# A change to a kernel

A Trainium2 kernel in Tile for eight cores. Each change is traced through the code before it is run; then its result is given, and at the end why.

## The inputs

From the reference program:

~~~python
kernel_name = 'mk_seq_postln_d1_jaxref_r4_da0119'
~~~

The reference program's inputs, by name, type and shape, before any split over the cores:

~~~text
L0_attn_x: bfloat16 [8, 512, 256]
L0_attn_sf_w: bfloat16 [256, 256]
L0_attn_sf_b: bfloat16 [256]
L0_attn_mask: bfloat16 [256, 256]
L0_attn_wq: bfloat16 [256, 256]
L0_attn_bq: bfloat16 [256]
L0_attn_wk: bfloat16 [256, 256]
L0_attn_bk: bfloat16 [256]
L0_attn_wv: bfloat16 [256, 256]
L0_attn_bv: bfloat16 [256]
L0_attn_wo: bfloat16 [256, 256]
L0_attn_bo: bfloat16 [256]
L0_attn_ff1_w: bfloat16 [1024, 256]
L0_attn_ff1_b: bfloat16 [1024]
L0_attn_ff2_w: bfloat16 [256, 1024]
L0_attn_ff2_b: bfloat16 [256]
L0_attn_g1: bfloat16 [256]
L0_attn_b1: bfloat16 [256]
L0_attn_g2: bfloat16 [256]
L0_attn_b2: bfloat16 [256]
L0_attn_g3: bfloat16 [256]
L0_attn_b3: bfloat16 [256]
L0_ffn_centroids: bfloat16 [8, 256]
L0_ffn_ln_g: bfloat16 [8, 256]
L0_ffn_ln_b: bfloat16 [8, 256]
L0_ffn_w1: bfloat16 [8, 1024, 256]
L0_ffn_b1: bfloat16 [8, 1024]
L0_ffn_w2: bfloat16 [8, 256, 1024]
L0_ffn_b2: bfloat16 [8, 256]
~~~

## The kernel

This version passes the check below.

~~~python
import numpy as np
import concourse.bass as bass
from concourse import mybir
from concourse.libnrt import PhysicalAddress, get_dma_mask_from_physical, logical_to_physical_core_id
F32 = mybir.dt.float32
BF = mybir.dt.bfloat16
F16 = mybir.dt.float16
ALU = mybir.AluOpType
ACTF = mybir.ActivationFunctionType
AX = mybir.AxisListType
ALL = ("core_a", "core_b", "hbm")
GROUPS = [list(range(8))]
CAP = 128
SP = 256
def input_shard_spec():
    return {
        "L0_attn_x": (ALL, None, None),
        "L0_attn_ff1_w": (ALL, None),
        "L0_attn_ff2_w": (None, ALL),
        "L0_ffn_w1": (ALL, None, None),
        "L0_ffn_w2": (ALL, None, None),
        "L0_ffn_ln_g": (ALL, None),
        "L0_ffn_ln_b": (ALL, None),
        "L0_ffn_b1": (ALL, None),
    }
def kernel(tc, ins, outs):
    nc = tc.nc
    I = {k.replace("L0_attn_", "").replace("L0_ffn_", "e_"): v[:] for k, v in ins.items()}
    out = outs[0]
    with (
        tc.sbuf_pool(name="keep", bufs=1) as kp,
        tc.sbuf_pool(name="work", bufs=2) as wk,
        tc.psum_pool(name="ps", bufs=1) as ps,
        tc.manual_schedule(engines={mybir.EngineType.PE, mybir.EngineType.DVE, mybir.EngineType.Activation}),
    ):
        ring = [list(range(8)), 0]
        by_dve, by_act, no_one = [[0, 1, 2], 0], [[3, 4, 5, 6], 0], [[7], 0]
        def set_ring(ids):
            ring[0], ring[1] = ids, 0
        def bank(shape, dt, name, ring=ring):
            b = ring[0][ring[1] % len(ring[0])]
            ring[1] += 1
            return ps.tile(shape, dt, name=name, tag="b%d" % b)
        xb = kp.tile([128, 4, 256], BF, name="xb")
        xsrc = I["x"][0].rearrange("(t p) f -> p t f", p=128)
        def load_nat(name, eng):
            t = kp.tile([128, 2, 256], BF, name="n_" + name)
            eng.dma_start(out=t[:], in_=I[name].rearrange("(o p) i -> p o i", p=128))
            return t
        def load_vecs(tile_, names, eng):
            r0 = 0
            for n in names:
                src = I[n]
                src = src.rearrange("(r f) -> r f", f=128) if len(src.shape) == 1 else src.rearrange("e (r f) -> (e r) f", f=128)
                k = src.shape[0]
                eng.dma_start(out=tile_[r0:r0 + k, :], in_=src)
                r0 += k
        zrow = kp.tile([1, 512], BF, name="zrow")
        nc.gpsimd.memset(zrow[:], 0.0)
        ident = kp.tile([128, 128], BF, name="ident")
        nc.gpsimd.memset(ident[:], 0.0)
        nc.gpsimd.affine_select(out=ident[:], in_=ident[:], pattern=[[-1, 128]], compare_op=ALU.not_equal,
                                fill=1.0, base=0, channel_multiplier=1)
        vr0 = kp.tile([4, 128], BF, name="vr0")
        load_vecs(vr0, ["g1", "b1"], nc.scalar)
        nc.sync.dma_start(out=xb[:, 0:2], in_=xsrc[:, 0:2])
        nc.sync.dma_start(out=xb[:, 2:4], in_=xsrc[:, 2:4])
        tc.keep_in_program_order(nc.scalar.preload_act_table(ACTF.Sqrt))
        rowb = kp.tile([1, 2, 256], BF, name="rowb")
        nc.sync.dma_start(out=rowb[:, 0, :], in_=I["sf_b"].unsqueeze(0))
        row2 = kp.tile([2, 1, 256], BF, name="row2")
        sfw_n = load_nat("sf_w", nc.sync)
        msk_n = load_nat("mask", nc.sync)
        wq_n = load_nat("wq", nc.sync)
        wk_n = load_nat("wk", nc.sync)
        wv_n = load_nat("wv", nc.sync)
        eps_t = kp.tile([128, 1], F32, name="eps_t")
        nc.gpsimd.memset(eps_t[:], 1e-5)
        ones1 = kp.tile([2, 128], BF, name="ones1")
        nc.gpsimd.memset(ones1[:], 1.0)
        vrA = kp.tile([8, 128], BF, name="vrA")
        load_vecs(vrA, ["g2", "b2", "bq", "bk"], nc.gpsimd)
        ARR = np.zeros((128, 16), np.float32)
        p = np.arange(128)
        ARR[:, 0] = ((p // 16) % 2 == 0)
        ARR[:, 1] = ((p // 16) % 2 == 1)
        for e in range(8):
            ARR[:, 2 + e] = e * SP + p
        cst_d = nc.inline_tensor(ARR)
        cst = kp.tile([128, 16], F32, name="cst")
        nc.gpsimd.dma_start(out=cst[:], in_=cst_d[:])
        vrB = kp.tile([24, 128], BF, name="vrB")
        load_vecs(vrB, ["e_ln_g", "e_ln_b", "e_b1", "g3", "b3", "ff1_b"], nc.gpsimd)
        w1_n = kp.tile([128, 8, 256], BF, name="w1_n", tag="A")
        nc.sync.dma_start(out=w1_n[:], in_=I["e_w1"][0].rearrange("(c p) d -> p c d", p=128))
        w2_n = kp.tile([128, 2, 1024], BF, name="w2_n", tag="B")
        nc.sync.dma_start(out=w2_n[:], in_=I["e_w2"][0].rearrange("(o p) f -> p o f", p=128))
        ff1_n = kp.tile([128, 256], BF, name="ff1_n")
        nc.sync.dma_start(out=ff1_n[:], in_=I["ff1_w"])
        ff2_n = kp.tile([128, 2, 128], BF, name="ff2_n")
        nc.sync.dma_start(out=ff2_n[:], in_=I["ff2_w"].rearrange("(o p) i -> p o i", p=128))
        nc.sync.dma_start(out=rowb[:, 1, :], in_=I["bv"].unsqueeze(0))
        wo_n = load_nat("wo", nc.sync)
        nc.sync.dma_start(out=row2[0:1, 0, :], in_=I["sf_b"].unsqueeze(0))
        nc.sync.dma_start(out=row2[1:2, 0, :], in_=I["bo"].unsqueeze(0))
        f2_bc = kp.tile([128, 256], BF, name="f2_bc")
        nc.sync.dma_start(out=f2_bc[:], in_=I["ff2_b"].unsqueeze(0).broadcast_to([128, 256]))
        cen_n = kp.tile([8, 256], BF, name="cen_n")
        nc.sync.dma_start(out=cen_n[:], in_=I["e_centroids"])
        eb2 = kp.tile([8, 256], BF, name="eb2")
        nc.sync.dma_start(out=eb2[:], in_=I["e_b2"])
        caus = kp.tile([128, 128], BF, name="caus")
        nc.gpsimd.memset(caus[:], 1.0)
        nc.gpsimd.affine_select(out=caus[:], in_=caus[:], pattern=[[1, 128]], compare_op=ALU.is_ge,
                                fill=0.0, base=0, channel_multiplier=-1)
        va = kp.tile([128, 4, 16, 32], BF, name="va")
        nc.gpsimd.memset(va[:, :, :, 17:32], 0.0)
        nc.gpsimd.memset(va[:, :, :, 16:17], 1.0)
        act_copy, dve_copy = nc.scalar.copy, nc.vector.tensor_copy
        def warm(n, ring=ring):
            if n:
                junk = bank([128, 4, 128], F32, "junk", ring)
                for _ in range(n):
                    nc.tensor.matmul(junk[:], lhsT=ident[:], rhs=ident[:].unsqueeze(1).broadcast_to([128, 4, 128]),
                                     start=True, stop=True)
        def ln_stats(src_of, name):
            mv = wk.tile([128, 2, 2], F32, name="mv_" + name, bufs=2)
            sts = []
            for i in range(2):
                st = wk.tile([128, 6], F32, name="st", bufs=4)
                nc.vector.bn_stats(out=st[:], in_=src_of(i))
                sts.append(st)
            for i in range(2):
                nc.vector.bn_aggr(out=mv[:, i, :], in_=sts[i][:])
            return mv
        def ln_sd(mv, name):
            sd = wk.tile([128, 2], F32, name="sd_" + name, bufs=2)
            nc.scalar.activation(out=sd[:], in_=mv[:, :, 1], func=ACTF.Sqrt, bias=eps_t[:], scale=1.0)
            return sd
        def ln_apply(src_of, mv, sd, name):
            rs = wk.tile([128, 2], F32, name="rs_" + name, bufs=2)
            nc.vector.reciprocal(out=rs[:], in_=sd[:])
            xhs = []
            for i in range(2):
                xh = wk.tile([128, 256], BF, name="xh", bufs=4)
                nc.vector.tensor_scalar(out=xh[:], in0=src_of(i), scalar1=mv[:, i, 0:1], scalar2=rs[:, i:i + 1],
                                        op0=ALU.subtract, op1=ALU.mult)
                xhs.append(xh)
            return xhs
        def pair_T(xhs, dst, h, g, b, dve=True):
            trs = [bank([128, 256], BF, "tr") for _ in range(2)]
            for k in range(2):
                for i in range(2):
                    nc.tensor.transpose(out=trs[k][:, i * 128:(i + 1) * 128], in_=xhs[i][:, k * 128:(k + 1) * 128],
                                        identity=ident[:])
            def evac():
                for k in range(2):
                    d = dst[:, k, h * 256:(h + 1) * 256]
                    if k and dve:
                        nc.vector.tensor_scalar(out=d, in0=trs[k][:], scalar1=g(k), scalar2=b(k), op0=ALU.mult, op1=ALU.add)
                    else:
                        nc.scalar.activation(out=d, in_=trs[k][:], func=ACTF.Identity, scale=g(k), bias=b(k))
            return evac
        def weight_T(nat, ring=ring):
            tr = bank([128, 2, 256], BF, "trw", ring)
            for k in range(2):
                for o in range(2):
                    nc.tensor.transpose(out=tr[:, k, o * 128:(o + 1) * 128], in_=nat[:, o, k * 128:(k + 1) * 128],
                                        identity=ident[:])
            return tr
        def weight_out(tr, name, copy):
            wt = kp.tile([128, 2, 256], BF, name="t_" + name)
            copy(out=wt[:], in_=tr[:])
            return wt
        def vec_T(rows, n, ring=ring):
            tr = bank([128, n], BF, "trv", ring)
            nc.tensor.transpose(out=tr[:], in_=rows[:], identity=ident[0:n, 0:n])
            return tr
        def vec_out(tr, n, name):
            c = kp.tile([128, n], F32, name=name)
            nc.vector.tensor_copy(out=c[:], in_=tr[:])
            return c
        def bias_bank(brow, name, ring=ring):
            acc = bank([128, 2, 256], F32, name, ring)
            nc.tensor.matmul(acc[:], lhsT=ones1[0:1], rhs=rowb[:, brow:brow + 1, :].broadcast_to([1, 2, 256]),
                             start=True, stop=True)
            return acc
        def add_mm(dst, lhsT, rhs):
            nc.tensor.matmul(dst, lhsT=lhsT, rhs=rhs, start=False, stop=True, skip_group_check=True)
        lnT = kp.tile([128, 2, 512], BF, name="ln1T", tag="lnT_a")
        xp = lambda h: (lambda i: xb[:, 2 * h + i])
        accs1 = [ps.tile([128, 2, 256], F32, name="acc1", tag="b%d" % b) for b in (7, 6)]
        x1p = lambda h: (lambda i: accs1[h][:, i, :])
        set_ring([0, 1, 2, 3, 4, 5])
        for h in range(2):
            nc.tensor.matmul(accs1[h][:].rearrange("p t f -> p (t f)"), lhsT=zrow[:, 0:128], rhs=zrow[:], start=True, stop=True)
        for h in range(2):
            for i in range(2):
                add_mm(accs1[h][:, i, :], ident[:], xb[:, 2 * h + i, :])
        mv0 = ln_stats(xp(0), "a0")
        mv1 = ln_stats(xp(1), "a1")
        sd0, sd1 = ln_sd(mv0, "a0"), ln_sd(mv1, "a1")
        xh0 = ln_apply(xp(0), mv0, sd0, "a0")
        trv0 = vec_T(vr0, 4)
        for h in range(2):
            add_mm(accs1[h][:], ones1[0:1], rowb[:, 0:1, :].broadcast_to([1, 2, 256]))
        g1c, b1c = (lambda k: c0[:, k:k + 1]), (lambda k: c0[:, 2 + k:3 + k])
        ev0 = pair_T(xh0, lnT, 0, g1c, b1c, dve=False)
        c0 = vec_out(trv0, 4, "c0")
        W_n = kp.tile([128, 2, 256], BF, name="W_n")
        nc.vector.tensor_tensor(out=W_n[:], in0=sfw_n[:], in1=msk_n[:], op=ALU.mult)
        xh1 = ln_apply(xp(1), mv1, sd1, "a1")
        trs = weight_T(W_n)
        sfT = weight_out(trs, "sf", dve_copy)
        ev1 = pair_T(xh1, lnT, 1, g1c, b1c)
        ev0()
        ev1()
        def sf_mm(h, accs1=accs1):
            for i in range(2):
                t = 2 * h + i
                for k in range(2):
                    add_mm(accs1[h][:, i, :], lnT[:, k, t * 128:(t + 1) * 128], sfT[:, k, :])
        sf_mm(0)
        mv0 = ln_stats(x1p(0), "b0")
        sf_mm(1)
        sd0 = ln_sd(mv0, "b0")
        mv1 = ln_stats(x1p(1), "b1")
        trq = weight_T(wq_n)
        wqT = weight_out(trq, "wq", act_copy)
        xh0 = ln_apply(x1p(0), mv0, sd0, "b0")
        trA = vec_T(vrA, 8)
        trk = weight_T(wk_n)
        sd1 = ln_sd(mv1, "b1")
        wkT = weight_out(trk, "wk", act_copy)
        wvT = weight_out(weight_T(wv_n), "wv", act_copy)
        warm(2)
        cA = vec_out(trA, 8, "cA")
        xh1 = ln_apply(x1p(1), mv1, sd1, "b1")
        q4b = kp.tile([128, 2], F32, name="q4b")
        nc.vector.tensor_scalar(out=q4b[:], in0=cA[:, 4:6], scalar1=0.25, scalar2=None, op0=ALU.mult)
        kb1 = kp.tile([128, 2], F32, name="kb1")
        nc.vector.tensor_scalar(out=kb1[:], in0=cA[:, 6:8], scalar1=cst[:, 1:2], scalar2=None, op0=ALU.mult)
        ln2T = kp.tile([128, 2, 512], BF, name="ln2T", tag="lnT_b")
        g2c, b2c = (lambda k: cA[:, k:k + 1]), (lambda k: cA[:, 2 + k:3 + k])
        WL = 4096 + 16
        wp = kp.tile([128, WL], BF, name="wp", tag="D")
        w1t = kp.tile([128, 2, 1024], BF, name="w1t", tag="H")
        def w1_T(k, ring=ring):
            trb = bank([128, 1024], BF, "trb", ring)
            for c in range(8):
                nc.tensor.transpose(out=trb[:, c * 128:(c + 1) * 128], in_=w1_n[:, c, k * 128:(k + 1) * 128],
                                    identity=ident[:])
            return trb
        def w1_block(k, ring, copy):
            trb = w1_T(k, ring)
            copy(out=w1t[:, k, :], in_=trb[:])
        def w2_T(h, ring=ring):
            trb = bank([128, 1024], BF, "trb2", ring)
            for cc in range(4):
                for o in range(2):
                    c = 4 * h + cc
                    nc.tensor.transpose(out=trb[:, cc * 256 + o * 128:cc * 256 + (o + 1) * 128],
                                        in_=w2_n[:, o, c * 128:(c + 1) * 128], identity=ident[:])
            return trb
        def w2_block(h, ring, copy):
            trb = w2_T(h, ring)
            copy(out=wp[:, 2048 + h * 1024:2048 + (h + 1) * 1024], in_=trb[:])
        pair_T(xh0, ln2T, 0, g2c, b2c, dve=False)()
        ev1 = pair_T(xh1, ln2T, 1, g2c, b2c)
        set_ring([0, 1, 3])
        tb0 = w1_T(0)
        ev1()
        dve_copy(out=w1t[:, 0, :], in_=tb0[:])
        ffp = kp.tile([128, 512], BF, name="ffp")
        def ff_block():
            trf = bank([128, 512], BF, "trf", by_dve)
            for k in range(2):
                nc.tensor.transpose(out=trf[:, k * 128:(k + 1) * 128], in_=ff1_n[:, k * 128:(k + 1) * 128], identity=ident[:])
            for o in range(2):
                nc.tensor.transpose(out=trf[:, 256 + o * 128:256 + (o + 1) * 128], in_=ff2_n[:, o, :], identity=ident[:])
            nc.vector.tensor_copy(out=ffp[:], in_=trf[:])
        def w_vec():
            cB = vec_out(vec_T(vrB, 24, by_dve), 24, "cB")
            for k in range(2):
                nc.gpsimd.tensor_scalar(out=wp[:, k * 1024:(k + 1) * 1024], in0=w1t[:, k, :], scalar1=cB[:, k:k + 1],
                                        scalar2=None, op0=ALU.mult)
            lbc = kp.tile([128, 2], BF, name="lbc")
            nc.vector.tensor_copy(out=lbc[:], in_=cB[:, 2:4])
            return cB, lbc
        def w_bias(cB, lbc):
            pb1 = bank([128, 8], F32, "pb1", by_dve)
            for c in range(8):
                for k in range(2):
                    nc.tensor.matmul(pb1[:, c:c + 1], lhsT=w1t[:, k, c * 128:(c + 1) * 128], rhs=lbc[:, k:k + 1],
                                     start=(k == 0), stop=(k == 1))
            b1f = kp.tile([128, 8], F32, name="b1f")
            nc.vector.tensor_tensor(out=b1f[:], in0=pb1[:], in1=cB[:, 4:12], op=ALU.add)
            nc.vector.tensor_copy(out=wp[:, 4096:4104], in_=b1f[:])
            nc.vector.tensor_tensor(out=wp[:, 4104:4112], in0=b1f[:], in1=wp[:, 4096:4104], op=ALU.subtract)
        def w_send():
            ffa = kp.tile([128, 8, 512], BF, name="ffa")
            wa = kp.tile([128, 8, WL], BF, name="wa")
            with tc.collective(replica_groups=GROUPS, shared_outs=[ffa[:], wa[:]], sems=2) as cc:
                m0, m1 = cc.sems
                inc0 = cc.remote_dma_broadcast_einops(ffa[:], ffp[:], remote_sem=m0, repeat="R p f -> S p R f")
                inc1 = cc.remote_dma_broadcast_einops(wa[:], wp[:], remote_sem=m1, repeat="R p f -> S p R f")
                cc.wait_inc(m0, inc0, acquire=[ffa[:]])
                cc.wait_inc(m1, inc1, acquire=[wa[:]])
            return ffa, wa
        qT = kp.tile([128, 2, 512], BF, name="qT", tag="I")
        kTm = kp.tile([128, 2, 2, 512], BF, name="kTm", tag="F")
        def qk(o, which, ring=ring):
            pq = bank([128, 512], F32, "pq", ring)
            for k in range(2):
                nc.tensor.matmul(pq[:], lhsT=(wqT if which == "q" else wkT)[:, k, o * 128:(o + 1) * 128], rhs=ln2T[:, k, :],
                                 start=(k == 0), stop=(k == 1))
            if which == "q":
                nc.scalar.activation(out=qT[:, o, :], in_=pq[:], func=ACTF.Identity, scale=0.25, bias=q4b[:, o:o + 1])
            elif which == "k0":
                nc.vector.tensor_scalar(out=kTm[:, 0, o, :], in0=pq[:], scalar1=cA[:, 6 + o:7 + o], scalar2=cst[:, 0:1],
                                        op0=ALU.add, op1=ALU.mult)
            else:
                nc.scalar.activation(out=kTm[:, 1, o, :], in_=pq[:], func=ACTF.Identity, scale=cst[:, 1:2],
                                     bias=kb1[:, o:o + 1])
        def v_proj(hh, copy, ring):
            pv = bias_bank(1, "pv", ring)
            for i in range(2):
                t = 2 * hh + i
                for k in range(2):
                    add_mm(pv[:, i, :], ln2T[:, k, t * 128:(t + 1) * 128], wvT[:, k, :])
            copy(out=va[:, 2 * hh:2 * hh + 2, :, 0:16], in_=pv[:].rearrange("p t (h d) -> p t h d", d=16))
        ctxn = kp.tile([128, 4, 256], BF, name="ctxn")
        rounds, chunk_p = {}, {}
        def open_round(r):
            att = kp.tile([128, 4096], BF, name="att", tag="att%d" % (r % 2))
            rounds[r] = (att[:, 0:2048].rearrange("p (h k q) -> p h k q", h=4, k=4),
                         att[:, 2048:4096].rearrange("p (h q) -> p h q", h=4))
            if r % 2 == 0:
                chunk_p[r // 2] = kp.tile([128, 4, 2, 256], BF, name="attp", tag="attp%d" % (r // 2))
        def score_mm(c, par, dst, j, kc, q0):
            nc.tensor.matmul(dst, lhsT=kTm[32 * j:32 * j + 32, par, c, kc * 128:(kc + 1) * 128],
                             rhs=qT[32 * j:32 * j + 32, c, q0:q0 + dst.shape[1]], start=True, stop=True)
        def scores(r, dj, oj):
            aD, aO = rounds[r]
            c, par = r // 2, r % 2
            dt = {j: bank([128, 4, 128], F32, "sd", by_dve) for j in dj}
            ot = {j: bank([128, 512], F32, "so", by_act) for j in oj}
            for step in range(4):
                for j in dj:
                    score_mm(c, par, dt[j][:, step, :], j, step, step * 128)
                for j in oj:
                    if step == 0:
                        score_mm(c, par, ot[j][:, 0:384], j, 0, 128)
                    elif step == 3:
                        score_mm(c, par, ot[j][:, 384:512], j, 2, 384)
            for j in dj:
                nc.vector.scalar_tensor_tensor(out=aD[:, j], in0=dt[j][:], scalar=0.0,
                                               in1=caus[:].unsqueeze(1).broadcast_to([128, 4, 128]),
                                               op0=ALU.max, op1=ALU.mult)
            for j in oj:
                nc.scalar.activation(out=aO[:, j], in_=ot[j][:], func=ACTF.Relu)
        def scores_kc1(c, js):
            pt = {j: bank([128, 2, 256], F32, "sp", by_act) for j in js}
            for par in range(2):
                for j in js:
                    score_mm(c, par, pt[j][:, par, :], j, 1, 256)
            for j in js:
                nc.scalar.activation(out=chunk_p[c][:, j], in_=pt[j][:], func=ACTF.Relu)
        def av(r, qcs, cx, js=(0, 1, 2, 3)):
            aD, aO = rounds[r]
            c, par = r // 2, r % 2
            for j in js:
                h = 8 * c + 2 * j + par
                for qi, qc in enumerate(qcs):
                    for kc in range(qc + 1):
                        if kc == qc:
                            lhs = aD[:, j, kc, :]
                        elif kc == 0:
                            lhs = aO[:, j, (qc - 1) * 128:qc * 128]
                        elif kc == 2:
                            lhs = aO[:, j, 384:512]
                        else:
                            lhs = chunk_p[c][:, j, par, (qc - 2) * 128:(qc - 1) * 128]
                        nc.tensor.matmul(cx[:, qi, j, :], lhsT=lhs, rhs=va[:, kc, h, :], start=(kc == 0), stop=(kc == qc))
        def norm(r, qcs, cx):
            c, par, n = r // 2, r % 2, len(qcs)
            rec = wk.tile([128, n, 4, 1], F32, name="rec%d" % n, bufs=2)
            nc.vector.tensor_scalar(out=rec[:], in0=cx[:, :, :, 16:17], scalar1=1e-9, scalar2=None, op0=ALU.add)
            nc.vector.reciprocal(out=rec[:], in_=rec[:])
            dst = ctxn[:, qcs[0]:qcs[0] + n, c * 128:(c + 1) * 128].rearrange("p t (j s d) -> p t j s d", s=2, d=16)
            nc.vector.tensor_tensor(out=dst[:, :, :, par, :], in0=cx[:, :, :, 0:16],
                                    in1=rec[:].broadcast_to([128, n, 4, 16]), op=ALU.mult)
        def cx_tile(b, n):
            return ps.tile([128, n, 4, 32], F32, name="cx", tag="b%d" % b)
        ctxT = kp.tile([128, 2, 512], BF, name="ctxT")
        def ctx_T(c, hh):
            tr = bank([128, 2, 128], BF, "trc", by_act)
            for i in range(2):
                nc.tensor.transpose(out=tr[:, i, :], in_=ctxn[:, 2 * hh + i, c * 128:(c + 1) * 128], identity=ident[:])
            nc.scalar.copy(out=ctxT[:, c, hh * 256:(hh + 1) * 256].rearrange("p (t q) -> p t q", t=2), in_=tr[:])
        ALLQ = (0, 1, 2, 3)
        qk(0, "k0", [[2], 0])
        qk(0, "q", [[5], 0])
        qk(0, "k1", [[4], 0])
        by_act[0] = [6, 3, 5, 4]
        lo, hi = (0, 1), (2, 3)
        open_round(0)
        scores(0, lo, hi)
        v_proj(0, act_copy, by_act)
        scores(0, hi, lo)
        scores_kc1(0, lo)
        v_proj(1, dve_copy, by_dve)
        for r in range(1, 4):
            open_round(r)
            scores(r, lo, hi)
            if r % 2:
                scores_kc1(r // 2, hi)
            cx = cx_tile(7, 4)
            av(r - 1, ALLQ, cx, lo)
            if r == 1:
                qk(1, "q", by_act)
            if r == 2:
                ff_block()
                w2_block(0, by_act, act_copy)
            scores(r, hi, lo)
            if r == 1:
                qk(1, "k0", by_dve)
            if r == 2:
                w_bias(cB, lbc)
            av(r - 1, ALLQ, cx, hi)
            if r % 2 == 0:
                scores_kc1(r // 2, lo)
            norm(r - 1, ALLQ, cx)
            if r == 1:
                qk(1, "k1", by_act)
                w1_block(1, by_dve, dve_copy)
                cB, lbc = w_vec()
            if r == 2:
                w2_block(1, by_dve, dve_copy)
                ffa, wa = w_send()
            if r == 3:
                ctx_T(0, 0)
                ctx_T(0, 1)
                woT = weight_out(weight_T(wo_n, by_act), "wo", act_copy)
        pacc = {}
        def x2_start(h):
            pacc[h] = ps.tile([128, 2, 256], F32, name="acc2", tag="b%d" % (0, 7)[h])
            nc.tensor.matmul(pacc[h][:], lhsT=ones1[0:2], rhs=row2[:].broadcast_to([2, 2, 256]), start=True, stop=True)
            for i in range(2):
                add_mm(pacc[h][:, i, :], ident[:], xb[:, 2 * h + i, :])
            sf_mm(h, pacc)
        def x2_wo(h):
            for i in range(2):
                t = 2 * h + i
                for c in range(2):
                    add_mm(pacc[h][:, i, :], ctxT[:, c, t * 128:(t + 1) * 128], woT[:, c, :])
        cxa, cxb = cx_tile(1, 2), cx_tile(2, 2)
        av(3, (0, 1), cxa)
        norm(3, (0, 1), cxa)
        av(3, (2, 3), cxb)
        x2_start(0)
        ctx_T(1, 0)
        norm(3, (2, 3), cxb)
        csum = kp.tile([8, 1], F32, name="csum")
        nc.vector.reduce_sum(out=csum[:], in_=cen_n[:], axis=AX.X)
        nc.vector.tensor_scalar(out=csum[:], in0=csum[:], scalar1=1.0 / 256, scalar2=None, op0=ALU.mult)
        cen_f = kp.tile([8, 256], F32, name="cen_f")
        nc.vector.tensor_scalar(out=cen_f[:], in0=cen_n[:], scalar1=csum[:], scalar2=None, op0=ALU.subtract)
        x2_wo(0)
        x2_start(1)
        ctx_T(1, 1)
        x2_wo(1)
        x0b = kp.tile([128, 4, 256], F32, name="x0b")
        for t in range(4):
            nc.gpsimd.tensor_tensor(out=x0b[:, t], in0=xb[:, t], in1=f2_bc[:], op=ALU.add)
        triu = kp.tile([128, 128], BF, name="triu")
        nc.gpsimd.memset(triu[:], 1.0)
        nc.gpsimd.affine_select(out=triu[:], in_=triu[:], pattern=[[1, 128]], compare_op=ALU.is_gt,
                                fill=0.0, base=0, channel_multiplier=-1)
        onesb = kp.tile([128, 128], BF, name="onesb")
        nc.gpsimd.memset(onesb[:], 1.0)
        onesh = kp.tile([128, 128], F16, name="onesh")
        nc.gpsimd.memset(onesh[:], 1.0)
        identf = kp.tile([128, 128], F32, name="identf")
        nc.gpsimd.tensor_copy(out=identf[:], in_=ident[:])
        iotah = kp.tile([128, 8, CAP], F16, name="iotah")
        nc.gpsimd.iota(iotah[:], pattern=[[SP, 8], [1, CAP]], base=0, channel_multiplier=0,
                       allow_small_or_imprecise_dtypes=True)
        ecst = kp.tile([128, 4, 8], F32, name="ecst")
        nc.gpsimd.iota(ecst[:], pattern=[[0, 4], [SP, 8]], base=0, channel_multiplier=0,
                       allow_small_or_imprecise_dtypes=True)
        rev8 = kp.tile([128, 4, 8], F32, name="rev8")
        nc.gpsimd.iota(rev8[:], pattern=[[0, 4], [-1, 8]], base=8, channel_multiplier=0,
                       allow_small_or_imprecise_dtypes=True)
        x0f = kp.tile([128, 4, 256], F32, name="x0f")
        x2p = lambda h: (lambda i: pacc[h][:, i, :])
        ln3T = kp.tile([128, 2, 512], BF, name="ln3T", tag="lnT_a")
        def x0_add(t):
            nc.vector.tensor_tensor(out=x0f[:, t], in0=pacc[t // 2][:, t % 2, :], in1=x0b[:, t], op=ALU.add)
        mv0 = ln_stats(x2p(0), "c0")
        sd0 = ln_sd(mv0, "c0")
        x0_add(0)
        xh0 = ln_apply(x2p(0), mv0, sd0, "c0")
        g3c, b3c = (lambda k: cB[:, 12 + k:13 + k]), (lambda k: cB[:, 14 + k:15 + k])
        f1b = lambda c: cB[:, 16 + c:17 + c]
        cT = kp.tile([128, 2, 8], F32, name="cT")
        def cen_T():
            trc = bank([128, 2, 8], F32, "trcen")
            for k in range(2):
                nc.tensor.transpose(out=trc[:, k, :], in_=cen_f[:, k * 128:(k + 1) * 128], identity=identf[0:8, 0:8])
            nc.scalar.copy(out=cT[:], in_=trc[:])
        set_ring([3, 4, 5, 6, 1, 2, 0])
        aff = ps.tile([128, 4, 8], F32, name="paff", tag="b7")
        warm(4)
        hT = kp.tile([128, 8, 512], BF, name="hT", tag="E")
        def ff1(h, cps):
            for cp in cps:
                ph = bank([128, 2, 256], F32, "ph")
                for ci in range(2):
                    c = 2 * cp + ci
                    for k in range(2):
                        nc.tensor.matmul(ph[:, ci, :], lhsT=ffa[:, c, k * 128:(k + 1) * 128],
                                         rhs=ln3T[:, k, h * 256:(h + 1) * 256], start=(k == 0), stop=(k == 1))
                for ci in range(2):
                    c = 2 * cp + ci
                    dst = hT[:, c, h * 256:(h + 1) * 256]
                    if cp % 2 == 0:
                        nc.scalar.activation(out=dst, in_=ph[:, ci, :], func=ACTF.Relu, bias=f1b(c))
                    else:
                        nc.vector.tensor_scalar(out=dst, in0=ph[:, ci, :], scalar1=f1b(c),
                                                scalar2=0.0, op0=ALU.add, op1=ALU.max)
        u = kp.tile([128, 4, 256], F32, name="u", tag="C")
        x2x = kp.tile([128, 4, 256], F32, name="x2x", tag="A")
        xg = kp.tile([128, 4, 256], BF, name="xg", tag="I")
        xT = kp.tile([128, 2, 512], F32, name="xT", tag="B")
        acc3 = {}
        def ff2_mm(t, cs):
            if cs[0] == 0:
                acc3[t] = bank([128, 256], F32, "acc3")
            for c in cs:
                nc.tensor.matmul(acc3[t][:], lhsT=hT[:, c, t * 128:(t + 1) * 128], rhs=ffa[:, c, 256:512],
                                 start=(c == 0), stop=(c == 7))
        def ff2_out(t):
            nc.vector.tensor_tensor(out=u[:, t], in0=acc3[t][:], in1=x0f[:, t], op=ALU.add)
        def ff2(t):
            ff2_mm(t, range(8))
            ff2_out(t)
        def u_T(t):
            tr = bank([128, 2, 128], F32, "trx")
            for k in range(2):
                nc.tensor.transpose(out=tr[:, k, :], in_=u[:, t, k * 128:(k + 1) * 128], identity=identf[:])
            nc.scalar.copy(out=xT[:, :, t * 128:(t + 1) * 128], in_=tr[:])
        def raw_aff(t):
            for k in range(2):
                nc.tensor.matmul(aff[:, t, :], lhsT=xT[:, k, t * 128:(t + 1) * 128], rhs=cT[:, k, :],
                                 start=(k == 0), stop=(k == 1))
        r1 = kp.tile([128, 4], F32, name="r1")
        rr4 = kp.tile([128, 4], F32, name="rr4")
        nb4 = kp.tile([128, 4], F32, name="nb4")
        post = {}
        post_mv = [kp.tile([128, 2, 2], F32, name="post_mv%d" % h) for h in range(2)]
        def post_st(t):
            st = wk.tile([128, 6], F32, name="st", bufs=4)
            nc.vector.bn_stats(out=st[:], in_=u[:, t])
            nc.vector.bn_aggr(out=post_mv[t // 2][:, t % 2, :], in_=st[:])
        def post_a(h):
            post[h] = post_mv[h], ln_sd(post_mv[h], "post%d" % h)
        def post_b(h):
            mv, sd = post[h]
            r = r1[:, 2 * h:2 * h + 2]
            nc.vector.reciprocal(out=r, in_=sd[:])
            vv = wk.tile([128, 2], F32, name="vv", bufs=2)
            nc.vector.tensor_tensor(out=vv[:], in0=r, in1=mv[:, :, 1], op=ALU.mult)
            r2 = wk.tile([128, 2], F32, name="r2", bufs=2)
            nc.vector.tensor_scalar(out=r2[:], in0=r, scalar1=2.0, scalar2=None, op0=ALU.mult)
            nc.vector.tensor_tensor(out=vv[:], in0=vv[:], in1=r, op=ALU.mult)
            sd2 = wk.tile([128, 2], F32, name="sd2", bufs=2)
            nc.scalar.activation(out=sd2[:], in_=vv[:], func=ACTF.Sqrt, bias=eps_t[:], scale=1.0)
            for i in range(2):
                t = 2 * h + i
                nc.gpsimd.tensor_scalar(out=x2x[:, t], in0=u[:, t], scalar1=mv[:, i, 0:1], scalar2=r2[:, i:i + 1],
                                        op0=ALU.subtract, op1=ALU.mult)
            post[h] = mv, sd2
        def post_c(h):
            mv, sd2 = post[h]
            rr = rr4[:, 2 * h:2 * h + 2]
            nc.vector.reciprocal(out=rr, in_=sd2[:])
            yield
            nc.vector.tensor_tensor(out=rr, in0=rr, in1=r1[:, 2 * h:2 * h + 2], op=ALU.mult)
            yield
            nc.vector.scalar_tensor_tensor(out=nb4[:, 2 * h:2 * h + 2], in0=mv[:, :, 0], scalar=-1.0, in1=rr, op0=ALU.mult,
                                           op1=ALU.mult)
            yield
        def post_d(t, act):
            if act:
                nc.scalar.activation(out=xg[:, t], in_=u[:, t], func=ACTF.Identity, scale=rr4[:, t:t + 1],
                                     bias=nb4[:, t:t + 1])
            else:
                nc.vector.tensor_scalar(out=xg[:, t], in0=u[:, t], scalar1=post_mv[t // 2][:, t % 2, 0:1],
                                        scalar2=rr4[:, t:t + 1], op0=ALU.subtract, op1=ALU.mult)
        pair_T(xh0, ln3T, 0, g3c, b3c)()
        warm(3)
        mv1 = ln_stats(x2p(1), "c1")
        sd1 = ln_sd(mv1, "c1")
        ff1(0, (0,))
        x0_add(1)
        xh1 = ln_apply(x2p(1), mv1, sd1, "c1")
        x0_add(2)
        x0_add(3)
        ff1(0, (1,))
        pair_T(xh1, ln3T, 1, g3c, b3c)()
        ff1(0, (2, 3))
        ff1(1, (0, 1))
        cen_T()
        ff1(1, (2, 3))
        ff2(0)
        post_st(0)
        ff2(1)
        post_st(1)
        post_a(0)
        ff2(2)
        u_T(0)
        u_T(1)
        ff2_mm(3, range(4))
        post_b(0)
        post_st(2)
        u_T(2)
        ff2_mm(3, range(4, 8))
        for _ in post_c(0):
            pass
        ff2_out(3)
        raw_aff(0)
        warm(1)
        post_d(0, False)
        post_st(3)
        u_T(3)
        post_a(1)
        raw_aff(1)
        raw_aff(2)
        post_d(1, False)
        raw_aff(3)
        post_b(1)
        warm(4)
        pc1 = post_c(1)
        amax = kp.tile([128, 4, 1], F32, name="amax")
        nc.vector.reduce_max(out=amax[:], in_=aff[:], axis=AX.X)
        next(pc1)
        eq = kp.tile([128, 4, 8], F32, name="eq")
        nc.vector.tensor_tensor(out=eq[:], in0=aff[:], in1=amax[:].broadcast_to([128, 4, 8]), op=ALU.is_equal)
        next(pc1)
        nc.vector.tensor_tensor(out=eq[:], in0=eq[:], in1=rev8[:], op=ALU.mult)
        next(pc1)
        post_d(2, True)
        post_d(3, True)
        first = kp.tile([128, 4, 1], F32, name="first")
        nc.vector.reduce_max(out=first[:], in_=eq[:], axis=AX.X)
        oneh = kp.tile([128, 4, 8], BF, name="oneh")
        nc.vector.tensor_tensor(out=oneh[:], in0=rev8[:], in1=first[:].broadcast_to([128, 4, 8]), op=ALU.is_equal)
        pcum = ps.tile([128, 5, 8], F32, name="pcum", tag="b7")
        nc.tensor.matmul(pcum[:, 0:4], lhsT=triu[:], rhs=oneh[:], start=True, stop=False)
        for t in range(3):
            m = 3 - t
            nc.tensor.matmul(pcum[:, t + 1:4, :], lhsT=onesb[:], rhs=oneh[:, t:t + 1, :].broadcast_to([128, m, 8]),
                             start=False, stop=(t == 2))
        for t in range(4):
            nc.tensor.matmul(pcum[:, 4, :], lhsT=onesb[:], rhs=oneh[:, t, :], start=(t == 0), stop=(t == 3))
        warm(4)
        posn = kp.tile([128, 4, 8], F32, name="posn")
        slot = kp.tile([128, 4, 1], F32, name="slot")
        P = kp.tile([128, 4, 8, CAP], BF, name="P", tag="D")
        def to_slots(rank):
            nc.vector.scalar_tensor_tensor(out=posn[:], in0=rank, scalar=float(SP - 1), in1=ecst[:], op0=ALU.min, op1=ALU.add)
            nc.vector.tensor_tensor(out=posn[:], in0=posn[:], in1=oneh[:], op=ALU.mult)
            nc.vector.reduce_sum(out=slot[:], in_=posn[:], axis=AX.X)
        def one_hots(h):
            for t in range(4):
                nc.vector.tensor_scalar(out=P[:, t, 4 * h:4 * h + 4], in0=iotah[:, 4 * h:4 * h + 4],
                                        scalar1=slot[:, t, :], scalar2=None, op0=ALU.is_equal)
        dgs = {}
        def slot_diag():
            for t in range(4):
                dgs[t] = wk.tile([128, 128], F16, name="dg", bufs=4)
                nc.vector.tensor_scalar(out=dgs[t][:], in0=ident[:], scalar1=slot[:, t, :], scalar2=None, op0=ALU.mult)
        to_slots(pcum[:, 0:4])
        one_hots(0)
        ranks = kp.tile([128, 4, 8], F32, name="ranks")
        over = kp.tile([1, 1], mybir.dt.int32, name="over")
        most = kp.tile([1, 1], F32, name="most")
        nc.vector.reduce_max(out=most[:], in_=pcum[0:1, 4, :], axis=AX.X)
        nc.vector.tensor_scalar(out=over[:], in0=most[:], scalar1=float(CAP), scalar2=None, op0=ALU.is_gt)
        one_hots(1)
        slot_diag()
        nc.vector.tensor_copy(out=ranks[:], in_=pcum[:, 0:4])
        alin = kp.tile([128, 4], F32, name="alin")
        nc.gpsimd.tensor_tensor(out=alin[:], in0=amax[:].rearrange("p t o -> p (t o)"), in1=r1[:], op=ALU.mult)
        alpha = kp.tile([128, 4], F32, name="alpha")
        nc.scalar.activation(out=alpha[:], in_=alin[:], func=ACTF.Sigmoid)
        nc.scalar.preload_act_table(ACTF.Sqrt)
        ohT = kp.tile([8, 512], BF, name="ohT")
        set_ring([0, 1, 2, 3, 4, 5])
        accs = [ps.tile([128, 2, 256], F32, name="facc", tag="b%d" % i) for i in (6, 7)]
        xsT = kp.tile([128, 2, 8, CAP], BF, name="xsT", tag="F")
        def gather(h):
            pg = [bank([128, 4, CAP], F32, "pg") for _ in range(2)]
            for t in range(4):
                for k in range(2):
                    nc.tensor.matmul(pg[k][:], lhsT=xg[:, t, k * 128:(k + 1) * 128], rhs=P[:, t, 4 * h:4 * h + 4],
                                     start=(t == 0), stop=(t == 3))
            for k in range(2):
                (dve_copy if k else act_copy)(out=xsT[:, k, 4 * h:4 * h + 4], in_=pg[k][:])
        b1a = kp.tile([128, 8, 8], F32, name="b1a")
        nc.gpsimd.tensor_tensor(out=b1a[:], in0=wa[:, :, 4096:4104], in1=wa[:, :, 4104:4112], op=ALU.add)
        PT = kp.tile([128, 8, 512], BF, name="PT", tag="E")
        Y = kp.tile([128, 8, 256], BF, name="Y", tag="G")
        sb = kp.tile([128, 512], F16, name="sb")
        def slot_rows():
            psb = bank([128, 512], F32, "psb")
            for t in range(4):
                nc.tensor.matmul(psb[:, t * 128:(t + 1) * 128], lhsT=onesh[:], rhs=dgs[t][:], start=True, stop=True)
            nc.scalar.copy(out=sb[:], in_=psb[:])
        def combine_init():
            for i in range(2):
                nc.tensor.matmul(accs[i][:].rearrange("p t f -> p (t f)"), lhsT=zrow[:, 0:128], rhs=zrow[:], start=True, stop=True)
                for j in range(2):
                    t = 2 * i + j
                    nc.tensor.matmul(accs[i][:, j, :], lhsT=ohT[:, t * 128:(t + 1) * 128], rhs=eb2[:], start=False, stop=True,
                                     skip_group_check=True)
        gather(0)
        spill = nc.values_load(over[0:1, 0:1], min_val=0, max_val=1)
        gather(1)
        slot_rows()
        troh = bank([8, 512], BF, "troh")
        for t in range(4):
            nc.tensor.transpose(out=troh[:, t * 128:(t + 1) * 128], in_=oneh[:, t, :], identity=ident[:])
        nc.scalar.copy(out=ohT[:], in_=troh[:])
        hts = {}
        def mm1(e):
            ht = wk.tile([128, 8, CAP], BF, name="ht", bufs=3)
            b1 = b1a[:, e]
            for g in range(2):
                ph = bank([128, 4, CAP], F32, "ph1")
                for cc in range(4):
                    c = 4 * g + cc
                    for k in range(2):
                        nc.tensor.matmul(ph[:, cc, :], lhsT=wa[:, e, k * 1024 + c * 128:k * 1024 + (c + 1) * 128],
                                         rhs=xsT[:, k, e, :], start=(k == 0), stop=(k == 1))
                for cc in range(4):
                    c = 4 * g + cc
                    if g == 0:
                        nc.scalar.activation(out=ht[:, c, :], in_=ph[:, cc, :], func=ACTF.Relu, bias=b1[:, c:c + 1])
                    else:
                        nc.vector.tensor_scalar(out=ht[:, c, :], in0=ph[:, cc, :], scalar1=b1[:, c:c + 1], scalar2=0.0,
                                                op0=ALU.add, op1=ALU.max)
            hts[e] = ht
        def mm2(e):
            py = bank([128, 256], F32, "py")
            for c in range(8):
                nc.tensor.matmul(py[:], lhsT=hts[e][:, c, :], rhs=wa[:, e, 2048 + c * 256:2048 + (c + 1) * 256],
                                 start=(c == 0), stop=(c == 7))
            nc.scalar.copy(out=Y[:, e, :], in_=py[:])
            nc.vector.tensor_scalar(out=PT[:, e, :], in0=sb[:], scalar1=cst[:, 2 + e:3 + e], scalar2=None,
                                    op0=ALU.is_equal)
        def comb(e):
            for t in range(4):
                nc.tensor.matmul(accs[t // 2][:, t % 2, :], lhsT=PT[:, e, t * 128:(t + 1) * 128], rhs=Y[:, e, :],
                                 start=False, stop=True, skip_group_check=True)
        mm1(0)
        mm1(1)
        combine_init()
        mm2(0)
        for e in range(2, 8):
            mm1(e)
            mm2(e - 1)
            comb(e - 2)
        comb(6)
        mm2(7)
        comb(7)
        with tc.If(spill > 0, preferred_fallthrough_block=False):
            for _ in range(3):
                low = kp.tile([128, 4, 8], F32, name="low")
                nc.vector.tensor_scalar(out=ranks[:], in0=ranks[:], scalar1=float(-CAP), scalar2=None, op0=ALU.add)
                nc.vector.tensor_scalar(out=low[:], in0=ranks[:], scalar1=0.0, scalar2=1024.0, op0=ALU.is_lt, op1=ALU.mult)
                nc.vector.tensor_tensor(out=low[:], in0=low[:], in1=ranks[:], op=ALU.add)
                to_slots(low[:])
                one_hots(0)
                one_hots(1)
                slot_diag()
                gather(0)
                gather(1)
                slot_rows()
                for e in range(8):
                    mm1(e)
                    mm2(e)
                    comb(e)
        ob = kp.tile([128, 4, 256], BF, name="ob", tag="H")
        og = [kp.tile([128, 2, 8, 256], BF, name="og", tag="att%d" % i) for i in range(2)]
        fin = {}
        def fin_a(t):
            z = wk.tile([128, 256], F32, name="z", bufs=3)
            nc.vector.scalar_tensor_tensor(out=z[:], in0=accs[t // 2][:, t % 2, :], scalar=alpha[:, t:t + 1], in1=x2x[:, t],
                                           op0=ALU.mult, op1=ALU.add)
            st = wk.tile([128, 6], F32, name="st", bufs=4)
            nc.vector.bn_stats(out=st[:], in_=z[:])
            mv = wk.tile([128, 2], F32, name="mvf", bufs=4)
            nc.vector.bn_aggr(out=mv[:], in_=st[:])
            sd = wk.tile([128, 1], F32, name="sdf", bufs=4)
            nc.scalar.activation(out=sd[:], in_=mv[:, 1:2], func=ACTF.Sqrt, bias=eps_t[:], scale=1.0)
            fin[t] = z, mv, sd
        def fin_b(t):
            z, mv, sd = fin[t]
            rs = wk.tile([128, 1], F32, name="rsf", bufs=4)
            nc.vector.reciprocal(out=rs[:], in_=sd[:])
            nc.vector.tensor_scalar(out=ob[:, t], in0=z[:], scalar1=mv[:, 0:1], scalar2=rs[:],
                                    op0=ALU.subtract, op1=ALU.mult)
        fin_a(0)
        for t in range(1, 4):
            fin_a(t)
            fin_b(t - 1)
        fin_b(3)
        dst = out.rearrange("r (t p) f -> t p r f", p=128)
        n_eng = None
        with tc.collective(replica_groups=GROUPS, shared_outs=[og[0][:], og[1][:]], sems=4) as cc:
            for arm in tc.SwitchCoreId([mybir.EngineType.Pool, mybir.EngineType.SP], n=256):
                rank = arm.logical % 8
                here = lambda r: logical_to_physical_core_id(arm.logical - rank + r, arm.node_id_4, trn_type="TRN2")
                if rank == 0:
                    cc.wait_entry_barrier(synchronizes=[og[0][:], og[1][:]])
                    for t in range(4):
                        nc.sync.dma_start(out=dst[t][:, 0], in_=ob[:, t])
                        n = sum(get_dma_mask_from_physical(here(r), here(0)).bit_count() for r in range(1, 8))
                        cc.wait_inc(cc.sems[t], n, acquire=[og[t // 2][:, t % 2]])
                        nc.sync.dma_start(out=dst[t][:, 1:8], in_=og[t // 2][:, t % 2, 1:8])
                else:
                    to = PhysicalAddress.from_phys(here(0), node_id=arm.node_id_4)
                    for t in range(4):
                        cc.remote_dma(og[t // 2][:, t % 2, rank], ob[:, t], remote_sem=cc.sems[t], pid=to.pnc,
                                      routing_id=to.rid, dma_engine_mask=get_dma_mask_from_physical(here(rank), here(0)))
~~~

## The check

Each version is built for the chip and then run in the instruction-level simulator with its race detector on. The run must end, and the outputs must be finite and agree with the reference within bounds. A version can fail by a data race, a semaphore race, a deadlock, NaN or inf, wrong values, a read of memory that it has not written, or a refusal by the build. The simulator fills memory that was never written with NaN and refuses most reads of bytes that still belong to an earlier tile. Tile gives a tile its slot at its first write; tiles of one tag take their slots in the order in which the code first writes them, while other ready work may be reordered; a deadlock over slots is found when the kernel is built.

## Change 1, to the kernel above

~~~diff
--- before.py
+++ after.py
@@ -147,6 +147,16 @@
                                         op0=ALU.subtract, op1=ALU.mult)
                 xhs.append(xh)
             return xhs
+        def ln_apply2(src_of, mv, sd, name):
+            rs = wk.tile([128, 2], F32, name="rs_" + name, bufs=2)
+            nc.vector.reciprocal(out=rs[:], in_=sd[:])
+            nb = wk.tile([128, 1], F32, name="nb_" + name, bufs=2)
+            xhs = [wk.tile([128, 256], BF, name="xh", bufs=4) for _ in range(2)]
+            nc.vector.scalar_tensor_tensor(out=nb[:], in0=mv[:, 0, 0:1], scalar=-1.0, in1=rs[:, 0:1], op0=ALU.mult, op1=ALU.mult)
+            nc.vector.tensor_scalar(out=xhs[1][:], in0=src_of(1), scalar1=mv[:, 1, 0:1], scalar2=rs[:, 1:2],
+                                    op0=ALU.subtract, op1=ALU.mult)
+            nc.scalar.activation(out=xhs[0][:], in_=src_of(0), func=ACTF.Identity, scale=rs[:, 0:1], bias=nb[:])
+            return xhs
         def pair_T(xhs, dst, h, g, b, dve=True):
             trs = [bank([128, 256], BF, "tr") for _ in range(2)]
             for k in range(2):
@@ -382,14 +392,20 @@
                         else:
                             lhs = chunk_p[c][:, j, par, (qc - 2) * 128:(qc - 1) * 128]
                         nc.tensor.matmul(cx[:, qi, j, :], lhsT=lhs, rhs=va[:, kc, h, :], start=(kc == 0), stop=(kc == qc))
-        def norm(r, qcs, cx):
+        def norm_steps(r, qcs, cx):
             c, par, n = r // 2, r % 2, len(qcs)
             rec = wk.tile([128, n, 4, 1], F32, name="rec%d" % n, bufs=2)
             nc.vector.tensor_scalar(out=rec[:], in0=cx[:, :, :, 16:17], scalar1=1e-9, scalar2=None, op0=ALU.add)
+            yield
             nc.vector.reciprocal(out=rec[:], in_=rec[:])
+            yield
             dst = ctxn[:, qcs[0]:qcs[0] + n, c * 128:(c + 1) * 128].rearrange("p t (j s d) -> p t j s d", s=2, d=16)
             nc.vector.tensor_tensor(out=dst[:, :, :, par, :], in0=cx[:, :, :, 0:16],
                                     in1=rec[:].broadcast_to([128, n, 4, 16]), op=ALU.mult)
+            yield
+        def norm(r, qcs, cx):
+            for _ in norm_steps(r, qcs, cx):
+                pass
         def cx_tile(b, n):
             return ps.tile([128, n, 4, 32], F32, name="cx", tag="b%d" % b)
         ctxT = kp.tile([128, 2, 512], BF, name="ctxT")
@@ -398,6 +414,17 @@
             for i in range(2):
                 nc.tensor.transpose(out=tr[:, i, :], in_=ctxn[:, 2 * hh + i, c * 128:(c + 1) * 128], identity=ident[:])
             nc.scalar.copy(out=ctxT[:, c, hh * 256:(hh + 1) * 256].rearrange("p (t q) -> p t q", t=2), in_=tr[:])
+        pacc = {}
+        def x2_start(h):
+            pacc[h] = ps.tile([128, 2, 256], F32, name="acc2", tag="b%d" % PB[h])
+            nc.tensor.matmul(pacc[h][:], lhsT=ones1[0:2], rhs=row2[:].broadcast_to([2, 2, 256]), start=True, stop=True)
+            for i in range(2):
+                add_mm(pacc[h][:, i, :], ident[:], xb[:, 2 * h + i, :])
+        def x2_wo(h):
+            for i in range(2):
+                t = 2 * h + i
+                for c in range(2):
+                    add_mm(pacc[h][:, i, :], ctxT[:, c, t * 128:(t + 1) * 128], woT[:, c, :])
         ALLQ = (0, 1, 2, 3)
         qk(0, "k0", [[2], 0])
         qk(0, "q", [[5], 0])
@@ -422,6 +449,8 @@
             if r == 2:
                 ff_block()
                 w2_block(0, by_act, act_copy)
+            if r == 3:
+                PB = [by_act[0][(by_act[1] + i) % 4] for i in range(2)]
             scores(r, hi, lo)
             if r == 1:
                 qk(1, "k0", by_dve)
@@ -439,36 +468,28 @@
                 w2_block(1, by_dve, dve_copy)
                 ffa, wa = w_send()
             if r == 3:
+                rest = [i for i in by_act[0] if i not in PB]
+                by_act[0], by_act[1] = rest, 0
                 ctx_T(0, 0)
                 ctx_T(0, 1)
+                x2_start(0)
+                sf_mm(0, pacc)
                 woT = weight_out(weight_T(wo_n, by_act), "wo", act_copy)
-        pacc = {}
-        def x2_start(h):
-            pacc[h] = ps.tile([128, 2, 256], F32, name="acc2", tag="b%d" % (0, 7)[h])
-            nc.tensor.matmul(pacc[h][:], lhsT=ones1[0:2], rhs=row2[:].broadcast_to([2, 2, 256]), start=True, stop=True)
-            for i in range(2):
-                add_mm(pacc[h][:, i, :], ident[:], xb[:, 2 * h + i, :])
-            sf_mm(h, pacc)
-        def x2_wo(h):
-            for i in range(2):
-                t = 2 * h + i
-                for c in range(2):
-                    add_mm(pacc[h][:, i, :], ctxT[:, c, t * 128:(t + 1) * 128], woT[:, c, :])
         cxa, cxb = cx_tile(1, 2), cx_tile(2, 2)
-        av(3, (0, 1), cxa)
-        norm(3, (0, 1), cxa)
-        av(3, (2, 3), cxb)
-        x2_start(0)
+        av(3, lo, cxa)
+        x2_start(1)
+        av(3, hi, cxb)
+        na, nb = norm_steps(3, lo, cxa), norm_steps(3, hi, cxb)
+        next(na)
+        next(na)
+        next(nb)
+        next(na)
+        next(nb)
+        next(nb)
         ctx_T(1, 0)
-        norm(3, (2, 3), cxb)
-        csum = kp.tile([8, 1], F32, name="csum")
-        nc.vector.reduce_sum(out=csum[:], in_=cen_n[:], axis=AX.X)
-        nc.vector.tensor_scalar(out=csum[:], in0=csum[:], scalar1=1.0 / 256, scalar2=None, op0=ALU.mult)
-        cen_f = kp.tile([8, 256], F32, name="cen_f")
-        nc.vector.tensor_scalar(out=cen_f[:], in0=cen_n[:], scalar1=csum[:], scalar2=None, op0=ALU.subtract)
+        sf_mm(1, pacc)
+        ctx_T(1, 1)
         x2_wo(0)
-        x2_start(1)
-        ctx_T(1, 1)
         x2_wo(1)
         x0b = kp.tile([128, 4, 256], F32, name="x0b")
         for t in range(4):
@@ -497,10 +518,16 @@
         ln3T = kp.tile([128, 2, 512], BF, name="ln3T", tag="lnT_a")
         def x0_add(t):
             nc.vector.tensor_tensor(out=x0f[:, t], in0=pacc[t // 2][:, t % 2, :], in1=x0b[:, t], op=ALU.add)
+        csum = kp.tile([8, 1], F32, name="csum")
+        nc.vector.reduce_sum(out=csum[:], in_=cen_n[:], axis=AX.X)
         mv0 = ln_stats(x2p(0), "c0")
         sd0 = ln_sd(mv0, "c0")
-        x0_add(0)
-        xh0 = ln_apply(x2p(0), mv0, sd0, "c0")
+        nc.vector.tensor_scalar(out=csum[:], in0=csum[:], scalar1=1.0 / 256, scalar2=None, op0=ALU.mult)
+        cen_f = kp.tile([8, 256], F32, name="cen_f")
+        nc.vector.tensor_scalar(out=cen_f[:], in0=cen_n[:], scalar1=csum[:], scalar2=None, op0=ALU.subtract)
+        xh0 = ln_apply2(x2p(0), mv0, sd0, "c0")
+        mv1 = ln_stats(x2p(1), "c1")
+        sd1 = ln_sd(mv1, "c1")
         g3c, b3c = (lambda k: cB[:, 12 + k:13 + k]), (lambda k: cB[:, 14 + k:15 + k])
         f1b = lambda c: cB[:, 16 + c:17 + c]
         cT = kp.tile([128, 2, 8], F32, name="cT")
@@ -509,7 +536,7 @@
             for k in range(2):
                 nc.tensor.transpose(out=trc[:, k, :], in_=cen_f[:, k * 128:(k + 1) * 128], identity=identf[0:8, 0:8])
             nc.scalar.copy(out=cT[:], in_=trc[:])
-        set_ring([3, 4, 5, 6, 1, 2, 0])
+        set_ring([0, 1, 2] + rest + PB)
         aff = ps.tile([128, 4, 8], F32, name="paff", tag="b7")
         warm(4)
         hT = kp.tile([128, 8, 512], BF, name="hT", tag="E")
@@ -600,15 +627,14 @@
                                         scalar2=rr4[:, t:t + 1], op0=ALU.subtract, op1=ALU.mult)
         pair_T(xh0, ln3T, 0, g3c, b3c)()
         warm(3)
-        mv1 = ln_stats(x2p(1), "c1")
-        sd1 = ln_sd(mv1, "c1")
+        x0_add(0)
+        x0_add(1)
+        xh1 = ln_apply2(x2p(1), mv1, sd1, "c1")
         ff1(0, (0,))
-        x0_add(1)
-        xh1 = ln_apply(x2p(1), mv1, sd1, "c1")
+        ff1(0, (1,))
+        pair_T(xh1, ln3T, 1, g3c, b3c)()
         x0_add(2)
         x0_add(3)
-        ff1(0, (1,))
-        pair_T(xh1, ln3T, 1, g3c, b3c)()
         ff1(0, (2, 3))
         ff1(1, (0, 1))
         cen_T()
~~~

### Trace

**Step 1. The hunks in order.**
- `ln_apply2` is new. It allocates `rs`, `nb` ([128,1] F32) and two `xh` tiles (tag `xh`, bufs=4). Half 1 goes on VectorE and half 0 on ScalarE with scale and bias pointers.
- `norm` becomes the generator `norm_steps` plus a draining wrapper.
- `pacc`, `x2_start` and `x2_wo` move up. `x2_start` takes its bank from `PB[h]` and no longer calls `sf_mm`.
- At r==3, `PB` is computed from `by_act`. Later `rest` becomes the `by_act` ring, and `x2_start(0)` and `sf_mm(0, pacc)` run inside the loop.
- The tail of attention issues both `av(3, ...)` calls, interleaves the norm steps, then the ctx transposes, `sf_mm(1, pacc)` and both `x2_wo`.
- `csum`/`cen_f` move after the tail. `ln_apply2` replaces `ln_apply` for c0 and c1, and c1's statistics move up.
- The ring becomes `set_ring([0, 1, 2] + rest + PB)`.
- `x0_add(0)` and `x0_add(1)` move ahead of `ff1(0, (0,))`. `x0_add(2)` and `x0_add(3)` move behind `pair_T(xh1, ...)()`.

**Step 2. `ln_apply2` operands.** `nb` is mean × −1 × rs, so ScalarE computes rs·x − mean·rs, which equals the subtract-then-multiply form. Every scale, bias and scalar pointer is [128,1] F32 in SBUF, and the data input of each half is one [128,256] PSUM read. Does two engines reading one bank of `pacc[0]` collide? The skill's PSUM page says ACT against DVE reads on one bank × quadrant do raise a collision, so an order is needed. Tile serialises same-bank pairs of two engines within a tensor. The order is VectorE, then ScalarE, and nothing between them waits backwards. `xhs[1]` is written before `xhs[0]`, but four slots cover the tiles in use.

**Step 3. `norm_steps`.** The `next` calls run na (add), na (reciprocal), nb (add), na (multiply), nb, nb. Two `rec2` tiles are live and bufs=2. Each generator yields three times and is advanced exactly three times, so both multiplies into `ctxn` are issued before `ctx_T(1, 0)`. That closes it.

**Step 4. What is `PB`?** Count `by_act` = [6,3,5,4] from index 0.
- Round 0: scores 6,3; v_proj 5; scores 4,6; kc1 3,5. Index 7.
- r=1: scores 4,6; kc1 3,5; q 4; scores 6,3; k1 5. Index 15.
- r=2: scores 4,6; w2 3; scores 5,4; kc1 6,3. Index 22.
- r=3: scores 5,4; kc1 6,3. Index 26.

26 % 4 = 2, so `PB` = [5,4]. `scores(3, hi, lo)` then takes b5 and b4, and `rest` = [6,3]. `ctx_T(0,0)` takes b6, `ctx_T(0,1)` b3, `wo` b6, `ctx_T(1,0)` b3 and `ctx_T(1,1)` b6.

**Step 5. Do `pacc` tiles get their banks?** `pacc[0]` on b5 follows the `so` tile read by ScalarE's Relu, issued earlier. `pacc[1]` on b4 is the same. `cxa` and `cxb` on b1 and b2 follow `sd` tiles read by VectorE earlier. `aff` on b7 follows round 3's `cx`, finished by `norm(2, ...)`. No backward wait appears.

**Step 6. Is the accumulation into `pacc` intact?** Each bank has one `start=True` matmul over the whole [128,2,256] tile, then only `start=False` adds. Nothing else starts a group in b5 or b4 meanwhile. `woT` is created at r==3 before `x2_wo`. `lnT` is read by `sf_mm(1, pacc)` before `ln3T` (same tag `lnT_a`) is first written.

**Step 7. The new ring.** It is [0,1,2,6,3,5,4], index 0. The default-ring `bank` calls, in code order, are:
1. `warm(4)`: b0.
2. `pair_T(xh0)`: b1 and b2, after `cxa`/`cxb` are drained by the norms.
3. `warm(3)`: b6.
4. `ff1(0, (0,))`: b3.
5. `ff1(0, (1,))`: b5.
6. `pair_T(xh1)`: `trs[0]` = b4, `trs[1]` = b0.

`cen_T` is only defined, ahead of these, and is called later.

**Step 8. Is b5 free at its reuse?** The readers of `pacc[0]` are `ln_stats`, both halves of `ln_apply2`, `x0_add(0)` and `x0_add(1)`. All stand before `ff1(0, (0,))`. This one closes on the moved `x0_add(1)` line.

**Step 9. Is b4 free at its reuse?** The readers of `pacc[1]` are `ln_stats(x2p(1), ...)`, `ln_apply2(x2p(1), ...)`, and `x0_add(2)` and `x0_add(3)`, through `in0=pacc[t // 2][:, t % 2, :]`. The last two now stand after `pair_T(xh1, ln3T, 1, g3c, b3c)()`. The release of a tile depends on all its accessors, and pool `ps` has bufs=1, so `trs[0]` cannot take b4 until `x0_add(3)` has run.

**Step 10. Can VectorE reach `x0_add(3)`?** `pair_T` has `dve=True` here, so its evacuation at k=1 is `nc.vector.tensor_scalar(out=d, in0=trs[k][:], ...)`. In VectorE's order it stands before `x0_add(2)`. It needs the transposes into `trs[1]`, which on TensorE follow those into `trs[0]`, since the loop runs k=0 first. So the cycle is: transposes into b4 wait for `x0_add(2)` and `x0_add(3)`; those are behind the k=1 evacuation; the evacuation waits for transposes behind the ones into b4.

Could the scheduler lift `x0_add(2)` forward? PE, DVE and Activation are all listed in `tc.manual_schedule(engines=...)`, which fixes the written order on these engines as the name and use show; its body is not printed. In the old code both adds preceded the pair, so no such wait existed there.

**Step 11. Remaining places.** `csum`/`cen_f` are written before `cen_T()` reads `cen_f`. `x0f` is written for all t before `ff2_out`. The names `rest` and `PB` are bound in the loop before use. None of these adds a fault.

**Step 12. Weighing.** The slot cycle on b4 does not depend on data or timing, and it is met when the kernel is built, ahead of any simulated access. The only doubt is whether the manual schedule really holds VectorE to written order. The forecast is a deadlock over the slot of tag `b4`.

Verdict before the run: it deadlocks (chance of passing: 4 in 100).

### Result

The version deadlocked.

~~~text
concourse.bass_interp.DeadlockException: Deadlock detected!
Tile tr_998 (needed by I-1000, InstMatmult from kernel.py::164) is waiting for a slot of tag 'b4' of pool 'ps' (bufs=1); all of that tag's slots are held by acc2_832.
If the tiles on a line above must be live at the same time, raise bufs= for their tag or give some of them another tag.
Core 0, ins I-1001, InstMatmult from kernel.py::164 deadlocked waiting for instruction I-1000, InstMatmult from kernel.py::164 to start in instruction I-1001
Core 0, ins I-1002, InstMatmult from kernel.py::164 deadlocked waiting for instruction I-1001, InstMatmult from kernel.py::164 to start in instruction I-1002
Core 0, ins I-1004, InstActivation from kernel.py::172 deadlocked waiting for instruction I-1000, InstMatmult from kernel.py::164 to complete in instruction I-1004
Core 0, ins I-1004, InstActivation from kernel.py::172 deadlocked waiting for instruction I-1001, InstMatmult from kernel.py::164 to complete in instruction I-1004
Core 0, ins I-1005, InstTensorScalarPtr from kernel.py::170 deadlocked waiting for instruction I-1002, InstMatmult from kernel.py::164 to complete in instruction I-1005
Core 0, ins I-1005, InstTensorScalarPtr from kernel.py::170 deadlocked waiting for instruction I-1003, InstMatmult from kernel.py::164 to complete in instruction I-1005
Core 0, ins I-1006, InstTensorTensor from kernel.py::520 deadlocked waiting for instruction I-1005, InstTensorScalarPtr from kernel.py::170 to start in instruction I-1006
Core 0, ins I-1007, InstTensorTensor from kernel.py::520 deadlocked waiting for instruction I-1006, InstTensorTensor from kernel.py::520 to start in instruction I-1007
Core 0, ins I-1009, InstMatmult from kernel.py::549 deadlocked waiting 
~~~

## Trying a fix

Steps 9 and 10 found it: `tr_998` is `trs[0]`, `acc2_832` is `pacc[1]`, I-1005 is the VectorE evacuation, and I-1006 and I-1007 are `x0_add(2)` and `x0_add(3)`. Both adds must precede the pair's evacuation on VectorE.

~~~diff
--- before.py
+++ after.py
@@ -633,7 +633,7 @@
         ff1(0, (0,))
         ff1(0, (1,))
-        pair_T(xh1, ln3T, 1, g3c, b3c)()
         x0_add(2)
         x0_add(3)
+        pair_T(xh1, ln3T, 1, g3c, b3c)()
         ff1(0, (2, 3))
         ff1(1, (0, 1))
~~~

Every reader of `pacc[1]` now stands before the pair, so b4 comes free without a wait on the pair's own evacuation. The adds need only `pacc[1]` and `x0b`, which precede them. The ring order and its counts stay as they were; recounted up to the gather, each later reuse of a bank follows the last reader of its earlier tile. The remaining risk is a fault in the long rewrite that the deadlock hid, such as a value or a race. Chance of passing: 93 in 100.

The patched version passed the check.

The pass shows that no deadlock over slots remained and that the check found no other fault in the rewrite; the patched version was not run on a chip. The patch cures the fault and gives up the late place of the last two adds. The cause's "must precede" is too strong: by recount, both warm-ups through `no_one` would move the pair to b3 and b5.

## Why change 1 failed

The rule comes from the code and the message: a slot is freed only after the last use of its tile, and VectorE keeps the written order. So where that last use is on VectorE, no earlier instruction of that engine may wait for the slot's next tile, directly or through the order of another engine. Here the evacuation reads `trs[1]` on b0, and waits for b4 only because TensorE issues the transposes into `trs[0]` first. In the starting kernel `pacc[1]` was on b7, outside the ring. The second pair took b0 and b3, and `x0_add(1)`, the last reader of b0's `pacc[0]`, preceded it.

On a chip. The build stops while the instructions are being ordered, so no program exists and nothing reaches a chip.

The trace in hindsight. Steps 4, 7, 9 and 10 decided it, and recounts of `by_act` (26), `PB` and the ring agree with them.

One slip, in step 1: "`x0_add(0)` and `x0_add(1)` move ahead of `ff1(0, (0,))`". `x0_add(0)` already stood ahead of it and moved later, past `ln_apply2` and the first pair; `x0_add(1)` alone moved ahead. Nothing rested on this. Step 10's remark on the old code gives the order of the adds but leaves out that `pacc[1]` was then on b7, outside the ring.

Step 10 took written order on VectorE from the name `manual_schedule`, its body unprinted. The failing run settles that doubt, since the first of the two adds waits there for the evacuation to start. That run did not test the closures in steps 2, 3 and 6; the patched version keeps those lines and passed, so the check found no fault in them.

To carry over. When PSUM banks are renumbered, or the last reads of an accumulator move later on an engine kept in written order, list who next takes that bank. Check that no earlier instruction on the reading engine waits for that taker, directly or through the order of another engine.
